# A change to a kernel

A Trainium2 kernel in raw Bass. Each change is traced through the code before it is run; then its result is given, and at the end why.

## The inputs

From the reference program:

~~~python
kernel_name = 'mk_gnn_preln_d1_gnn_r16_673c24'
~~~

The reference program's inputs, by name, type and shape:

~~~text
x: float32 [1024, 512]
src: int32 [16384]
dst: int32 [16384]
L0_gnn_cond: float32 [16, 256, 512]
L0_gnn_bn_w: float32 [512]
L0_gnn_bn_b: float32 [512]
L0_gnn_gcn_in_w: float32 [512, 512]
L0_gnn_gcn_in_b: float32 [512]
L0_gnn_gcn_out_w: float32 [512, 512]
L0_gnn_gcn_out_b: float32 [512]
L0_gnn_Wq: float32 [4, 512, 512]
L0_gnn_Wk: float32 [4, 512, 512]
L0_gnn_Wv: float32 [4, 512, 512]
L0_gnn_Wo: float32 [4, 512, 512]
L0_gnn_ln2_w: float32 [4, 512]
L0_gnn_ln2_b: float32 [4, 512]
L0_gnn_ln3_w: float32 [4, 512]
L0_gnn_ln3_b: float32 [4, 512]
L0_gnn_geglu_w: float32 [4, 512, 4096]
L0_gnn_geglu_b: float32 [4, 4096]
L0_gnn_ffo_w: float32 [4, 2048, 512]
L0_gnn_ffo_b: float32 [4, 512]
~~~

## The kernel

This version passes the check below. Parts that the changes do not touch are left out, as marked.

~~~python
import concourse.bass as bass
from concourse import mybir
from contextlib import ExitStack
def gnn_preln_kernel(
    nc: bass.Bass,
    x: bass.AP,
    src: bass.AP,
    dst: bass.AP,
    condT: bass.AP,
    pieces: bass.AP,
    cols: bass.AP,
    rows: bass.AP,
    out: bass.AP,
):
# ... lines 15 to 22 left out
    P = 128
    N, D = x.shape
    NT, KC = N // P, D // P
# ... lines 26 to 28 left out
    E = src.shape[0] * src.shape[1]
    CHUNKS = E // P
# ... lines 31 to 36 left out
    SETS = 2 * (MG - 1)
    A11, A12, A22, S1, S2, S3, S4 = range(7)
    A21 = S1
    DOWN_PIECE = [2, 6, 10, 14, 18, 22, 25, 28]
    AHEAD_PIECE = [5, 9, 13, 17, 21, 29, 30, 31]
    LOADS = (PIECES - SETS) // 2
    SET_PIECES = [DOWN_PIECE[q] + 1 + c for q in range(MG - 1) for c in range(2)]
    FIRST_ORDER = (0, 1, 2, 3, 8, 9, 4, 5, 6, 7)
    COL = {"bn_w": 0, "bn_b": 4, "ln2_w": 8, "ln2_b": 24, "ln3_w": 40, "ln3_b": 56, "geglu_b": 72}
    EPS = 1e-5
    FLUSHES = 3
    FLUSH = (CHUNKS + NT - 1) // FLUSHES
    SLOTS = CHUNKS + NT
# ... lines 50 to 55 stand in the diff
    FAR = 2.0 ** 14
    DECODE_AT = 11
    Q_SCALE = 0.125
    assert NT == GROUPS and L * 32 == 128 and FLUSH * FLUSHES == CHUNKS + NT - 1 and CHUNKS == P
    assert MID_LOW == MID_HIGH and FAR > 2 * DIGIT and FAR * (2 * P) < 2.0 ** 24
    assert (E + N) * (1 + 2.0 ** -8) < HEAVY * (PICKS - 1)
    assert P * SHIFT * MINUS == -(MID_LOW + DIGIT * MID_HIGH) and FLUSH * P + 1 <= 2 * MID_LOW + 1
    assert (FLUSH * P + 1) * DIGIT - DIGIT * MID_HIGH - MID_LOW < 2.0 ** 24 and MID_LOW + DIGIT * MID_HIGH < 2.0 ** 24
    with ExitStack() as ctx:
        def sb(name, shape, dt, where=ctx):
            return where.enter_context(nc.sbuf_tensor(name, shape, dt))
        def sem(name):
            return ctx.enter_context(nc.semaphore(name))
# ... lines 69 to 73 left out
        ident = sb("ident", [P, P], f32)
# ... lines 75 to 84 left out
        deg = sb("deg", [P, NT], f32)
# ... lines 86 to 91 left out
        index = sb("index", [P, 1], f32)
# ... lines 93 to 98 left out
        stairs = sb("stairs", [P, 33], f32)
# ... lines 100 to 102 left out
        def overlay(*uses):
            made = []
            for use in uses:
                with ExitStack() as where:
                    made.append([sb(*one, where) for one in use])
            big = max(sum(size(one) for one in use) for use in uses)
            ctx.enter_context(nc.sbuf_tensor(f"room_of_{uses[0][0][0]}", [P, big], mybir.dt.int8))
            return made
        def size(one):
            n = 2 if one[2] in (f16, i16) else 4
            for d in one[1][1:]:
# ... lines 114 to 119 left out
        (h,), (oh_s, oh_d, iota0, iota1, shift, minus, before, ones16, ind, ge, per_col, need_row), (_, raw0) = overlay(
            [("h", [P, NT, D], f32)],
            [("oh_s", [P, RING, P], f16), ("oh_d", [P, RING, HALF], f16), ("iota0", [P, SLOTS + 1], f16),
             ("iota1", [P, HALF], f16), ("shift", [P, HALF], f16), ("minus", [P, P], f16),
             ("before", [P, P], f16), ("ones16", [P, P], f16), ("ind", [P, NT, P], f16),
# ... lines 125 to 153 left out
        (d_low, d_high), (xs_hi,), (pe_, pn, z2, xT2_lo), (f0_hi, f0_lo) = overlay(
            [("d_low", [P, CHUNKS, 32], f16), ("d_high", [P, 32, CHUNKS], f16)],
# ... lines 156 to 163 left out
        (ends_i, low_i, pay, d5, chunk, lane, srt, bank_i), (pick0, lo_c0, xs_c0, later, ones_u), (
            qbd_hi, qbd_lo), (gel, ff) = overlay(
            [("ends_i", [P, 2, CHUNKS], i32), ("low_i", [P, CHUNKS], i32), ("pay", [P, 2, CHUNKS], f32),
             ("d5", [P, 2, CHUNKS], f16), ("chunk", [P, CHUNKS], f32),
             ("lane", [P, CHUNKS], f32), ("srt", [P, 4, SLOTS], f32), ("bank_i", [P, SLOTS], i32)],
            [("pick", [P, NT, PICKS], f32r), ("lo_c", [P, N], f32r), ("xs_c", [P, D], f32r), ("later", [P, P], f16),
             ("ones_u", [P, P], f16)],
            [("qbd_hi", [P, PAIRS, 2, P], f32r), ("qbd_lo", [P, PAIRS, 2, P], f32r)],
            [("gel", [P, 2, D], f32), ("ff", [P, 2, D], f32)])
        yT_hi = w_hi[:, 1:3].rearrange("p a c n -> p (a c n)").rearrange("p (k n) -> p k n", n=N)
        yT_lo = w_lo[:, 1:3].rearrange("p a c n -> p (a c n)").rearrange("p (k n) -> p k n", n=N)
        f_hi, f_lo = [f0_hi, f1_hi], [f0_lo, f1_lo]
        def yT_of(part, n):
            return (yT_hi, yT_lo)[part][:, n % KC, n // KC * HALF:(n // KC + 1) * HALF]
# ... lines 178 to 183 stand in the diff
        def halves(ap):
            return ap.rearrange("p (n two) -> p n two", two=2)
        def y_place(k):
            return x1[:, 2 * k:2 * k + 2, :].rearrange("p a n -> p (a n)")
        pay_word, lane_of = pay[:, 0, :], pay[:, 1, :]
        pay_half = halves(pay_word.bitcast(f16))
        minus_of = ends_i[:, :, :].rearrange("p a c -> p (a c)")[:, 0:SLOTS].bitcast(f32)
        def coded_by_scalar(j):
            return 0 < j % RING < RING - 1
        def batch_of(j):
            return [n for n in range(FLUSH * FLUSHES) if coded_by_scalar(n)
                    and (n // RING, n // FLUSH) == (j // RING, j // FLUSH)]
        def batches(f):
            made = [batch_of(j) for j in range(FLUSH * f, FLUSH * (f + 1)) if coded_by_scalar(j)]
            return [b for n, b in enumerate(made) if n == 0 or b != made[n - 1]]
        def batch_number(j):
            return sum(b[0] <= j for f in range(FLUSHES) for b in batches(f)) - 1
# ... lines 201 to 207 stand in the diff
            return (oh_s, oh_d) if j % (2 * RING) < RING else (oh_s2, oh_d2)
        def x_end(t):
            return (xs_a, xs_b)[t // (NT // 2)][:, t % (NT // 2), :]
        def z_end(t):
            if t < 4:
                return stage[:, t // 2, t % 2 * D:(t % 2 + 1) * D]
            return (gel, ff)[t // 6][:, t % 2, :]
        def flat(ap):
            return ap.rearrange("p a n -> p (a n)")
        def both_of(f, t):
            return (counts if f == 0 else dig_h)[:, t, 0:HALF].bitcast(i16)
        def low_of(f, t):
# ... lines 220 to 222 left out
        ps = ctx.enter_context(nc.psum_tensor("ps", [P, 8, 512], f32))
# ... lines 224 to 226 left out
        pos, chunk_up = ps[:, 7, 0:CHUNKS], ps[:, 7, CHUNKS:2 * CHUNKS]
# ... lines 228 to 234 left out
        raw_in = sem("raw_in")
        res_in = [sem("res_in0"), sem("res_in1")]
        at_out, low_out, low_in, out_done = sem("at_out"), sem("low_out"), sem("low_in"), sem("out_done")
        at_in = [sem(f"at_in{n}") for n in range(NT // 2)]
        waited = sem("waited")
        const_ok, iota_ok, before_ok = sem("const_ok"), sem("iota_ok"), sem("before_ok")
        ends_ok, ind_ok, d5_ok, pay_ok = sem("ends_ok"), sem("ind_ok"), sem("d5_ok"), sem("pay_ok")
        col_mm, col_ok, upto_ok, n_mm, need_ok = (sem("col_mm"), sem("col_ok"), sem("upto_ok"), sem("n_mm"),
                                                  sem("need_ok"))
        strip_ok, a_acc = sem("strip_ok"), sem("a_acc")
        start_mm, start_ok, rank_mm, pos_ok = sem("start_mm"), sem("start_ok"), sem("rank_mm"), sem("pos_ok")
        heavy_ok, order_mm, seat_ok, pick_ok, pick_mm, picked = (
# ... lines 247 to 253 stand in the diff
        x0_ok, x0_far, res_ok, x0_mm, x0T_ok = sem("x0_ok"), sem("x0_far"), sem("res_ok"), sem("x0_mm"), sem("x0T_ok")
        bn_ok, bnf_ok, y_far, y_hi, y_lo = sem("bn_ok"), sem("y_far"), sem("bnf_ok"), sem("y_hi"), sem("y_lo")
        c_hi, c_lo, c_near = sem("c_hi"), sem("c_lo"), sem("c_near")
# ... lines 257 to 263 stand in the diff
        k_mm, k_hi_ok, k_ok = sem("k_mm"), sem("k_hi_ok"), sem("k_ok")
        v_mm, v_hi_ok, v_ok = sem("v_mm"), sem("v_hi_ok"), sem("v_ok")
        s_mm, mx_ok, exp_ok, rinv_ok, pn_ok = (sem("s_mm"), sem("mx_ok"), sem("exp_ok"), sem("rinv_ok"),
                                               sem("pn_ok"))
        t_mm, pT_hi_ok, pT_ok, pv_mm = sem("t_mm"), sem("pT_hi_ok"), sem("pT_ok"), sem("pv_mm")
        z2_ok, t2_mm, full2_ok, x2_hi_ok, x2_ok = (sem("z2_ok"), sem("t2_mm"), sem("full2_ok"),
                                                   sem("x2_hi_ok"), sem("x2_ok"))
        q_mm, q_ok, qb_hi_ok, qb_ok, qb_zero = (sem("q_mm"), sem("q_ok"),
                                                       sem("qb_hi_ok"), sem("qb_ok"), sem("qb_zero"))
        o_part_ok = sem("o_part_ok")
        o_hi_ok, o_ok, wo_mm, h_att, z3_ok, h_bias = (sem("o_hi_ok"), sem("o_ok"), sem("wo_mm"),
                                                      sem("h_att"), sem("z3_ok"), sem("h_bias"))
        t3_mm, full3_ok, x3_hi_ok, x3_ok = sem("t3_mm"), sem("full3_ok"), sem("x3_hi_ok"), sem("x3_ok")
# ... lines 277 to 342 left out
        def _(sp):
# ... lines 344 to 350 left out
            def piece(n, slot, first=False):
                if not first:
                    sp.wait_ge(w_ok, n - 1)
# ... lines 354 to 360 left out
            sp.wait_ge(oh_used, CHUNKS + FLUSH * FLUSHES)
            sp.dma_start(raw0[:, :, :].rearrange("p a n -> p (a n)"), condT[0].rearrange("p k n -> p (k n)"))\
              .then_inc(raw_in, 16)
            sp.wait_ge(w_ok, 6)
# ... lines 365 to 370 left out
            sp.wait_ge(w_ok, FIRST_PIECES)
# ... lines 372 to 381 left out
            def layer(l, last=False):
                wait_apart(sp, w_ok, FIRST_PIECES + PIECES * l)
# ... lines 384 to 388 left out
                def load_piece(r, at):
                    sp.wait_ge(w_ok, FIRST_PIECES + PIECES * l + r - 1)
                    sp.dma_start(stage[:, r % 2, :], pieces[FIRST_PIECES + PIECES * l + at])                      .then_inc(stage_in[r % 2], 16)
# ... lines 392 to 395 left out
                def load_set(q, c):
                    r = set_piece(q, c)
                    place = stage[:, r % 2, :].rearrange("p (b k n) -> p b k n", b=4, k=2)
                    sp.wait_ge(w_ok, FIRST_PIECES + PIECES * l + r - 1)
# ... lines 400 to 414 left out
                sp.wait_ge(w_ok, FIRST_PIECES + PIECES * l + DOWN_PIECE[MG - 1] + 1)
# ... lines 416 to 433 left out
            sp.wait_ge(w_ok, FIRST_PIECES + PIECES * L)
            for half, buf in enumerate((xs_a, xs_b)):
# ... lines 436 to 446 left out
        def _(pool):
            pool.sem_inc(f_ok, 2)
            pool.sem_inc(x3_ok, 2)
            pool.memset(ident[:, :], 0.0).then_inc(const_ok, 1)
            pool.memset(mhalf[:, :], -0.5).then_inc(const_ok, 1)
            pool.wait_ge(const_ok, 2)
            pool.affine_select(out=ident[:, :], in_=ident[:, :], compare_op=ALU.not_equal, fill=1.0, base=0,
# ... lines 454 to 457 left out
            pool.iota(index[:, :], pattern=[[1, 1]], base=1, channel_multiplier=1,
# ... lines 459 to 461 left out
            pool.iota(steps[:, :], pattern=[[-2, 32]], base=1, channel_multiplier=0,
                      allow_small_or_imprecise_dtypes=True).then_inc(steps_ok, 1)
            pool.memset(shift[:, :], SHIFT).then_inc(const_ok, 1)
            pool.memset(minus[:, :], MINUS).then_inc(const_ok, 1)
            pool.iota(seats[:, :], pattern=[[1, PICKS]], base=1, channel_multiplier=0,
                      allow_small_or_imprecise_dtypes=True).then_inc(iota_ok, 1)
            pool.memset(ones_u[:, :], 1.0).then_inc(const_ok, 1)
            pool.memset(digit_c[:, :], DIGIT).then_inc(far_ok, 1)
            def rsqrt(k):
                pool.wait_ge(ln, 3 * k + 3)
                pool.tensor_tensor(rstd[:, :], veps[:, :], mhalf[:, 0:1], ALU.pow).then_inc(rs, 1)
            def w_low(n, slot, hi, lo):
                pool.wait_ge(w_hi_ok, n + 1)
                pool.tensor_tensor(lo, stage[:, slot, :], bits(hi), ALU.subtract).then_inc(w_ok, 1)
            pool.wait_ge(d5_ok, 1)
# ... lines 477 to 483 stand in the diff
                pool.tensor_scalar(x_veps[:, part], x_mv[:, part, 1], EPS, None, ALU.add).then_inc(x_rs, 1)
                pool.wait_ge(x_rs, 4 * half + 1)
                pool.tensor_tensor(x_rstd[:, part], x_veps[:, part], mhalf[:, part], ALU.pow).then_inc(x_rs, 1)
                pool.wait_ge(x_rs, 4 * half + 2)
                pool.tensor_tensor(x_nm[:, part], x_mv[:, part, 0], x_rstd[:, part], ALU.mult).then_inc(x_rs, 1)
                pool.wait_ge(x_rs, 4 * half + 3)
                pool.tensor_scalar(x_nm[:, part], x_nm[:, part], -1.0, None, ALU.mult).then_inc(x_rs, 1)
                if half == 0:
                    w_low(0, 0, attn_place(0, 0, 0), attn_place(1, 0, 0))
            pool.wait_ge(b_ln, 2 * KC)
            pool.tensor_scalar(x_veps[:, 0:KC], x_mv[:, 0:KC, 1], EPS, None, ALU.add).then_inc(b_rs, 1)
            pool.wait_ge(b_rs, 1)
            pool.tensor_tensor(x_veps[:, KC:2 * KC], x_veps[:, 0:KC], mhalf[:, 0:KC], ALU.pow).then_inc(b_rs, 1)
            pool.wait_ge(deg_ok, 1)
            pool.tensor_tensor(dinv[:, :], deg[:, :], mhalf[:, :], ALU.pow).then_inc(dinv_ok, 1)
# ... lines 499 to 520 left out
            for l in range(L):
# ... lines 522 to 560 left out
                def set_low(q, c):
# ... lines 562 to 570 left out
                    if full_set:
                        pool.tensor_tensor(lo[:, A21, :], stage[:, r % 2, 0:256], bits(hi[:, A21, :]),
                                           ALU.subtract).then_inc(w_ok, 1)
                    else:
                        pool.tensor_tensor(lo[:, 3:7, :], sums_s[:, :, :], bits(hi[:, 3:7, :]),
                                           ALU.subtract).then_inc(w_ok, 1)
# ... lines 577 to 613 left out
        def _(act):
# ... lines 615 to 622 left out
            act.activation(deg[:, :], ps[:, 0, 0:NT], ACT.Copy).then_inc(col_ok, 1)
            act.wait_ge(col_ok, 2)
            act.wait_ge(before_ok, 1)
            for b in range(NT):
                last = act.activation(upto[:, b, :], before[:, :], ACT.Identity, scale=deg[:, b:b + 1])
# ... lines 628 to 636 left out
            def d_apart(first, end):
                for v in range(first, end):
                    last = act.activation(d_high[:, v, :], d5[:, 1, :], ACT.Sign, scale=2.0, bias=steps[:, v:v + 1])
                last.then_inc(d_apart_ok, 1)
            act.wait_ge(d5_ok, 1)
            act.wait_ge(steps_ok, 1)
# ... lines 643 to 647 left out
            def x0T_of(t):
                act.wait_ge(x0_mm, t + 1)
                act.activation(x0T[:, :, t * P:(t + 1) * P],
                               ps[:, 4 + t % 4, :].rearrange("p (k n) -> p k n", n=P), ACT.Relu)\
                    .then_inc(x0T_ok, 1)
# ... lines 653 to 669 left out
            def signs(first, end):
                for c in range(first, end):
                    if not stair_by_vector(c):
                        sign(c)
            for n in range(2):
                w_high(n, n, attn_place(0, 0, n))
            for t in range(4):
                z1_of(t)
            act.wait_ge(iota_ok, 1)
            act.wait_ge(pos_ok, 4)
            signs(0, 8)
            for t in range(4):
                x0T_of(t)
            for t in range(4, NT):
                x0T_of(t)
            d_apart(18, 32)
            signs(8, G_FIRST + 1)
            for k in range(KC):
# ... lines 688 to 696 stand in the diff
            def a_digits(f):
                def cut_at(t):
                    if f == 2:
                        act.wait_ge(a_acc, t + 1)
                    act.activation(high_of(f, t), ps[:, t, :], ACT.Copy, scale=1 / DIGIT).then_inc(a_digit, 1)
                def high(t):
                    act.wait_ge(a_dec, t + 1)
                    act.activation(at_hi[:, t, :], at16[:, t, :], ACT.Copy, bias=FLUSHES * MID_LOW,
                                   accum_out=rows_sum[:, t:t + 1]).then_inc(a_hi, 1)
                act.wait_ge(oh_used, CHUNKS + FLUSH * (f + 1))
                for t in range(NT):
                    cut_at(t)
# ... lines 709 to 724 left out
            def code_weigh(batch):
                first, end, n = batch[0], batch[-1] + 1, batch_number(batch[0])
                if end > 2 * RING:
                    act.wait_ge(oh_used, CHUNKS + end - 2 * RING)
                act.wait_ge(apart_ok, apart_by_scalar(end - 1))
                act.activation(ring_of(first)[0][:, first % RING:first % RING + end - first, :],
                               far[:, n % 2, 0:end - first, :], ACT.Relu, scale=-1.0, bias=digit_c[:, 0:1])\
# ... lines 732 to 757 left out
            for l in range(L):
# ... lines 759 to 904 left out
                def blocks_high(q, c):
# ... lines 906 to 909 left out
                    elif q > 1:
                        act.wait_ge(block_mm, 7 * (short_set(l, q - 1, c) + 1))
                    elif c:
# ... lines 913 to 1020 left out
        def _(dve):
            dve.sem_inc(o_part_ok, 2)
            dve.sem_inc(h_att, 1)
            def norm_stats(k, parts):
                for n, part in enumerate(parts):
# ... lines 1026 to 1038 left out
            dve.tensor_scalar(before[:, :], iota1[:, 0:P], index[:, 0:1], None, ALU.is_gt).then_inc(before_ok, 1)
            dve.tensor_scalar(later[:, :], iota1[:, 0:P], index[:, 0:1], None, ALU.is_gt).then_inc(before_ok, 1)
# ... lines 1041 to 1046 left out
            for b in range(NT):
                last = dve.tensor_scalar(ind[:, b, :], blk_i, float(b), None, ALU.is_equal)
# ... lines 1049 to 1051 left out
            dve.tensor_scalar(pay_half[:, :, 1], ends_i[:, 1, :], 1.0, -0.5, ALU.add, ALU.mult).then_inc(pay_ok, 1)
            dve.tensor_scalar(pay_half[:, :, 0], low_i[:, :], -0.5, None, ALU.mult).then_inc(pay_ok, 1)
# ... lines 1054 to 1066 left out
            dve.tensor_scalar(start_c[:, :], ps[:, 1, NT:2 * NT], float(P), (P - 1) / 2, ALU.mult, ALU.subtract)\
# ... lines 1068 to 1071 left out
            for b in range(NT):
                last = dve.scalar_tensor_tensor(pos_in[:, b, :], ps[:, 2 + b // 4, b % 4 * P:(b % 4 + 1) * P],
                                                start_c[:, b:b + 1], ind[:, b, :], ALU.add, ALU.mult)
# ... lines 1075 to 1078 left out
            dve.tensor_scalar(chunk_up, pos, 1.0 / P, ROUND, ALU.mult, ALU.add).then_inc(pos_ok, 1)
# ... lines 1080 to 1082 left out
            dve.scalar_tensor_tensor(lane[:, :], chunk[:, :], -float(P), pos, ALU.mult, ALU.add).then_inc(pos_ok, 1)
            def strips():
                dve.memset(strip[:, 0:3 * P], 0.0).then_inc(strip_ok, 1)
                dve.tensor_scalar(strip[:, 3 * P:], iota1[:, :], index[:, 0:1], None, ALU.is_equal).then_inc(strip_ok, 1)
                dve.tensor_scalar(one_of[1], iota1[:, 0:P], index[:, 0:1], DIGIT, ALU.is_equal, ALU.mult)\
                    .then_inc(strip_ok, 1)
            def z1_by_vector(t):
                dve.wait_ge(x_rs, 8)
                dve.tensor_scalar(z1[:, t, :], x1[:, t, :], x_rstd[:, t:t + 1], x_nm[:, t:t + 1], ALU.mult, ALU.add)\
                    .then_inc(x0_far, 1)
            def batch_stats(half):
                dve.wait_ge(x0T_ok, NT // 2 * (half + 1))
                for k in range(KC):
                    last = dve.bn_stats(x_stats[:, 2 * k + half, :], x0T[:, k, half * HALF:(half + 1) * HALF])
                last.then_inc(b_ln, KC // 2)
                if half:
                    dve.wait_ge(b_ln, KC)
                    for k in range(KC):
                        dve.bn_aggr(x_mv[:, k, :], x_stats[:, 2 * k:2 * k + 2, :].rearrange("p a s -> p (a s)"))\
                            .then_inc(b_ln, 1)
            def batch_scale():
                dve.wait_ge(b_rs, 2)
                dve.wait_ge(cols_in, 16)
                sc, sh = bn[:, 0:KC], bn[:, KC:2 * KC]
                dve.tensor_tensor(sc, x_veps[:, KC:2 * KC], cols_sb[:, COL["bn_w"]:COL["bn_w"] + KC], ALU.mult)\
                    .then_inc(bn_ok, 1)
                dve.wait_ge(bn_ok, 1)
                dve.tensor_tensor(sh, x_mv[:, 0:KC, 0], sc, ALU.mult).then_inc(bn_ok, 1)
                dve.wait_ge(bn_ok, 2)
                dve.tensor_tensor(sh, cols_sb[:, COL["bn_b"]:COL["bn_b"] + KC], sh, ALU.subtract).then_inc(bn_ok, 1)
            def scatter(c):
                if c >= RING:
                    dve.wait_ge(oh_used, c - RING + 1)
                if stair_by_vector(c):
                    dve.tensor_scalar(oh_d[:, c % RING, 0:SLOTS + 1], iota0[:, :], chunk[:, c:c + 1], 2.0,
                                      ALU.is_lt, ALU.mult)
                dve.tensor_scalar(oh_d[:, c % RING, 2 * P:4 * P].bitcast(f32), lane_of, lane[:, c:c + 1],
                                  pay_word[:, c:c + 1], ALU.is_equal, ALU.mult).then_inc(oh_ok, 1)
            def cond_low(n, slot, part, raw):
                wait_apart(dve, c_hi, 2 * n + part + 1)
                place = slice(2 * part, 2 * part + 2)
                dve.tensor_tensor(cond_lo[slot][:, place, :].rearrange("p k n -> p (k n)"), raw[:, part, :],
                                  bits(cond_hi[slot][:, place, :].rearrange("p k n -> p (k n)")), ALU.subtract)\
                    .then_inc(c_lo, 1)
            def xs_low(t):
                dve.wait_ge(xs_hi_ok, t + 1)
                dve.scalar_tensor_tensor(xs_lo[:, t, :], ps[:, 4 + t % 4, :], dinv[:, t:t + 1], bits(xs_hi[:, t, :]),
                                         ALU.mult, ALU.subtract).then_inc(xs_lo_ok, 1)
            def first_w_low(n):
                dve.wait_ge(w_hi_ok, n + 1)
# ... lines 1133 to 1141 stand in the diff
                    .then_inc(bnf_ok, 1)
            def y_low(k):
                if k < 2:
                    dve.wait_ge(bnf_ok, k + 1)
                else:
                    dve.wait_ge(y_far, k - 1)
                dve.wait_ge(y_hi, k + 1)
                dve.tensor_tensor(yT_lo[:, k, :], y_place(k), bits(yT_hi[:, k, :]), ALU.subtract).then_inc(y_lo, 1)
            def scatters(first, end):
                for c in range(first, end):
                    scatter(c)
            x_stats_of(1)
            dve.wait_ge(pay_ok, 3)
            dve.wait_ge(pos_ok, 5)
# ... lines 1156 to 1185 stand in the diff
                        .then_inc(ge_ok, 1)
                if c == 64:
# ... lines 1188 to 1195 stand in the diff
            dve.tensor_copy(to, ps[:, 0, 0:SLOTS]).then_inc(srt_ok, 1)
            dve.tensor_copy(of, ps[:, 1, 0:SLOTS]).then_inc(srt_ok, 1)
            dve.wait_ge(srt_ok, 2)
            dve.tensor_tensor(to_1, ps[:, 0, 1:SLOTS + 1], to, ALU.subtract).then_inc(srt_ok, 1)
            dve.tensor_tensor(of, ps[:, 1, 1:SLOTS + 1], of, ALU.subtract).then_inc(srt_ok, 1)
            dve.wait_ge(srt_ok, 4)
            dve.tensor_scalar(upper, to_1, HALF + 1.0, None, ALU.is_ge).then_inc(srt_ok, 1)
            dve.tensor_scalar(w, to_1, 1.0, None, ALU.is_ge).then_inc(srt_ok, 1)
            dve.tensor_scalar(minus_of, of, -FAR, DIGIT, ALU.mult, ALU.add).then_inc(srt_ok, 1)
            dve.wait_ge(srt_ok, 6)
            dve.scalar_tensor_tensor(to, upper, -float(HALF), to_1, ALU.mult, ALU.add).then_inc(srt_ok, 1)
            dve.scalar_tensor_tensor(w, upper, DIGIT - 1.0, w, ALU.mult, ALU.add).then_inc(srt_ok, 1)
            dve.wait_ge(srt_ok, 9)
            dve.tensor_tensor(minus_of, minus_of, w, ALU.subtract).then_inc(srt_ok, 1)
            def one_hots(j):
                n, slot = CHUNKS + j, j % RING
# ... lines 1212 to 1214 left out
                if not coded_by_scalar(j):
                    dve.tensor_scalar(s_place[:, slot, :], iota0[:, 0:P], of[:, j:j + 1], w[:, j:j + 1],
                                      ALU.is_equal, ALU.mult)
                dve.tensor_scalar(d_place[:, slot, :], iota1[:, :], to[:, j:j + 1], None, ALU.is_equal)\
                    .then_inc(oh_ok, 1)
            def take_low(f, t):
                dve.wait_ge(a_digit, NT * f + t + 1)
                dve.scalar_tensor_tensor(low_of(f, t), high_of(f, t), -DIGIT, ps[:, t, :],
                                         ALU.mult, ALU.add).then_inc(a_low, 1)
# ... lines 1224 to 1234 left out
            for j in range(FLUSH * FLUSHES):
                one_hots(j)
                if j == 1:
                    xs_low(NT - 1)
# ... lines 1239 to 1244 left out
            def pick_rows():
                dve.wait_ge(seat_ok, 1)
                dve.wait_ge(iota_ok, 4)
                dve.tensor_tensor(pick[0][:, :, :], seats[:, :].unsqueeze(1).broadcast_to([P, NT, PICKS]),
                                  seat[:, :].unsqueeze(2).broadcast_to([P, NT, PICKS]), ALU.is_equal)\
# ... lines 1250 to 1274 left out
            dve.scalar_tensor_tensor(seat[:, :], ps[:, NT - 1, 0:NT], 1.0, heavy[:, :], ALU.add, ALU.mult)\
# ... lines 1276 to 1284 left out
            def gcn_out(use, t):
                if use:
                    dve.wait_ge(g_mm, NT + t + 1)
                    dve.wait_ge(x1_ok, NT + t + 1)
                    dve.scalar_tensor_tensor(h[:, t, :], ps[:, t, :], dinv[:, t:t + 1], z_end(t),
                                             ALU.mult, ALU.add).then_inc(res_ok, 1)
                else:
                    dve.wait_ge(agg_mm, t + 1)
                    dve.scalar_tensor_tensor(h[:, t, :], ps[:, t, :], dinv[:, t:t + 1], bias_row[:, :],
                                             ALU.mult, ALU.add).then_inc(gcn_ok, 1)
            def hs_low(t):
                dve.wait_ge(xs_hi_ok, NT + TAIL_ORDER.index(t) + 1)
                dve.scalar_tensor_tensor(hs_lo[:, t, :], h[:, t, :], dinv[:, t:t + 1], bits(xs_hi[:, t, :]),
                                         ALU.mult, ALU.subtract).then_inc(xs_lo_ok, 1)
            def y_end_low(n):
                dve.wait_ge(y_hi, KC + n + 1)
                dve.tensor_tensor(yT_of(1, n), ps[:, n, :], bits(yT_of(0, n)), ALU.subtract).then_inc(y_lo, 1)
            def gcn_end():
# ... lines 1303 to 1312 left out
                dve.wait_ge(w_ok, FIRST_PIECES + PIECES * L)
# ... lines 1314 to 1317 left out
            def z2_of(g, k, place=z2):
                norm_wait(k)
                dve.tensor_scalar(place[:, :], h[:, g, :], mv[:, 0:1], rstd[:, 0:1],
                                  ALU.subtract, ALU.mult).then_inc(z2_ok, 1)
# ... lines 1322 to 1332 left out
            def first_z2(use, tiles):
                if tiles[0] == 0:
                    dve.wait_ge(first_rs, use + 1)
                for t in tiles:
                    dve.tensor_scalar(z2_first[t], h[:, t, :], first_mv[:, t, 0:1], first_rstd[:, t:t + 1],
                                      ALU.subtract, ALU.mult).then_inc(z2_ok, 1)
# ... lines 1339 to 1359 left out
            for l in range(L):
# ... lines 1361 to 1369 left out
                def first_x2_full(k):
                    wait_apart(dve, t2_mm, 2 * FIRST * l + k + 1)
                    dve.tensor_scalar(z3[:, k, :], ps[:, FIRST_BANK[k], :],
                                      cols_sb[:, bass.ds(COL["ln2_w"] + KC * l + k, 1)],
                                      cols_sb[:, bass.ds(COL["ln2_b"] + KC * l + k, 1)],
                                      ALU.mult, ALU.add).then_inc(full2_ok, 1)
# ... lines 1376 to 1380 left out
                def x2_full(t):
                    dve.wait_ge(t2_mm, 2 * FIRST * l + FIRST + t + 1)
                    for k in range(KC):
                        last = dve.tensor_scalar(full[:, 0, k * P:(k + 1) * P], ps[:, X_BANK, k * P:(k + 1) * P],
                                                 cols_sb[:, bass.ds(COL["ln2_w"] + KC * l + k, 1)],
                                                 cols_sb[:, bass.ds(COL["ln2_b"] + KC * l + k, 1)],
                                                 ALU.mult, ALU.add)
# ... lines 1388 to 1414 left out
                def softmax(u):
# ... lines 1416 to 1418 left out
                    for b in range(2):
                        last = dve.tensor_scalar(pn[:, b, :], pe_[:, b, :], rinv[:, b:b + 1], None, ALU.mult)
# ... lines 1421 to 1467 left out
                def z3_of(g, k):
                    norm_wait(k)
                    dve.tensor_scalar(z3[:, g, :], h[:, g, :], mv[:, 0:1], rstd[:, 0:1],
                                      ALU.subtract, ALU.mult).then_inc(z3_ok, 1)
# ... lines 1472 to 1476 left out
                def up_low(r):
                    n = FIRST_PIECES + PIECES * l + r
                    wait_apart(dve, w_hi_ok, n + 1)
                    dve.tensor_tensor(up_place(1, 0, r), stage[:, r, :], bits(up_place(0, 0, r)), ALU.subtract)\
                        .then_inc(w_ok, 1)
# ... lines 1482 to 1525 left out
                def mlp_step(s):
# ... lines 1527 to 1529 left out
                    dve.scalar_tensor_tensor(ff[:, s % 2, :], ps[:, step_bank(0, 0, s, 0), :], value_bias(0, s % 2),
                                             gel[:, s % 2, :], ALU.add, ALU.mult).then_inc(ff_ok, 1)
# ... lines 1532 to 1547 left out
                def weight_sums(q, c):
# ... lines 1549 to 1553 left out
                    dve.wait_ge(w_ok, FIRST_PIECES + PIECES * l + before_it + 1)
# ... lines 1555 to 1572 left out
                def set_last(q, c):
# ... lines 1574 to 1581 left out
                    dve.tensor_tensor(ff[:, 0, :], ps[:, z, :], gel[:, 0, :], ALU.mult).then_inc(ff_ok, 1)
# ... lines 1583 to 1586 left out
                    dve.scalar_tensor_tensor(ff[:, 1, :], ps[:, x, :], value_bias(q, c), gel[:, 1, :],
                                             ALU.add, ALU.mult).then_inc(ff_ok, 1)
                def full_set(e):
# ... lines 1590 to 1593 left out
                    dve.scalar_tensor_tensor(ff[:, e, :], ps[:, (z, x)[e], :], value_bias(1, 0), gel[:, e, :],
                                             ALU.add, ALU.mult).then_inc(ff_ok, 1)
# ... lines 1596 to 1633 left out
                for q in range(1, MG):
# ... lines 1635 to 1644 left out
                    elif l < L - 1:
# ... lines 1646 to 1649 left out
                if l < L - 1:
                    r = AHEAD_PIECE[MG - 1]
                    wait_apart(dve, w_hi_ok, FIRST_PIECES + PIECES * l + r + 1)
                    dve.tensor_tensor(attn_place(1, 3, 1), stage[:, r % 2, :], bits(attn_place(0, 3, 1)),
                                      ALU.subtract).then_inc(w_ok, 1)
# ... lines 1655 to 1657 left out
        def _(pe):
            def product(bank, steps, first=True, last=True):
                n = len(steps)
                for i, (l_hi, l_lo, r_hi, r_lo) in enumerate(steps):
                    pe.matmul(bank, l_hi, r_hi, start=(first and i == 0), stop=False)
                    pe.matmul(bank, l_hi, r_lo, start=False, stop=False)
                    end = pe.matmul(bank, l_lo, r_hi, start=False, stop=(last and i == n - 1))
                return end
            pe.wait_ge(const_ok, 4)
            pe.wait_ge(ind_ok, 1)
            for b in range(NT):
                last = pe.matmul(ps[:, 0, b:b + 1], ind[:, b, :], ones16[:, 0:1], start=True, stop=True)
            last.then_inc(col_mm, 1)
            def x_transpose(t):
                if t < 4:
                    pe.wait_ge(x0_ok, t + 1)
                else:
                    pe.wait_ge(x0_far, t - 3)
                    pe.wait_ge(x0T_ok, t - 3)
                for k in range(KC):
                    last = pe.transpose(ps[:, 4 + t % 4, k * P:(k + 1) * P], z1[:, t, k * P:(k + 1) * P], ident[:, :])
# ... lines 1679 to 1683 left out
            for half in range(2):
                part = slice(4 * half, 4 * half + 4)
                pe.matmul(ps[:, 2 + half, :], before[:, :], ind[:, part, :].rearrange("p b n -> p (b n)"),
# ... lines 1687 to 1694 left out
            def g_product(t, bank, ks=range(KC)):
                r = slice(t * P, (t + 1) * P)
                last = product(ps[:, bank, :], [(yT_hi[:, k, r], yT_lo[:, k, r], w_hi[:, 0, k, :], w_lo[:, 0, k, :])
                                                for k in ks], ks.start == 0, ks.stop == KC)
                if ks.stop == KC:
                    last.then_inc(g_mm, 1)
            for t in range(4):
                if t == 3:
                    pe.wait_ge(pos_ok, 5)
                x_transpose(t)
            for c in range(CHUNKS):
                pe.wait_ge(sign_ok, stairs_by_scalar(c))
                pe.wait_ge(oh_ok, c + 1)
                codes = halves(oh_d[:, c % RING, 2 * P:4 * P])
                for a in range(2):
                    last = pe.matmul(ps[:, a, 0:SLOTS + 1], codes[:, :, 1 - a], oh_d[:, c % RING, 0:SLOTS + 1],
                                     start=(c == 0), stop=(c == CHUNKS - 1))
                last.then_inc(oh_used, 1)
# ... lines 1713 to 1739 stand in the diff
                    if f:
                        pe.wait_ge(a_low, NT * f - NT + t + 1)
                    elif t >= 4:
                        pe.wait_ge(xs_lo_ok, t + 1)
                    pe.matmul(ps[:, t, :], minus[:, :], shift[:, :], start=True, stop=(f > 0))
                    if f == 0:
                        at = 3 * P - t % 4 * P
                        pe.matmul(ps[:, t, :], one_of[t // 4], strip[:, at:at + HALF], start=False, stop=True)
            pe.wait_ge(srt_ok, 9)
            pe.wait_ge(strip_ok, 3)
            pe.wait_ge(deg_ok, 1)
            pe.wait_ge(bank_ok, 1)
            pe.wait_ge(const_ok, 6)
            for j in range(FLUSH * FLUSHES):
                if j % FLUSH == 0:
                    open_sums(j // FLUSH)
                if j % RING == 0:
                    _, at = nc.values_load_multi_w_load_instructions(
                        bank_i[0:1, j:j + RING], engines=[mybir.EngineType.PE], min_val=0, max_val=N // P * HALF - HALF,
                        skip_runtime_bounds_check_because="a count of blocks, 1 to 8, times 512 less 512")
                n, slot = CHUNKS + j, j % RING
# ... lines 1761 to 1764 left out
                pe.matmul(sums[:, bass.ds(at[j % RING], HALF)], s_place[:, slot, :], d_place[:, slot, :],
                          start=False, stop=False, skip_group_check=True).then_inc(oh_used, 1)
            def aggregate():
                spare = NT - 1
                early = 5
                def one(s, t):
# ... lines 1771 to 1774 left out
                def half(t, which):
                    for s in range(which * NT // 2, (which + 1) * NT // 2):
                        last = one(s, t)
# ... lines 1778 to 1808 left out
                for s, tiles in ((0, range(0, 6)), (1, range(0, 6)), (0, range(6, spare)), (1, range(6, spare)),
# ... lines 1810 to 1813 left out
                    for t in tiles:
                        if s == 0:
                            free(t)
                        one(s, t)
# ... lines 1818 to 1834 left out
            for l in range(L):
# ... lines 1836 to 1857 left out
                def p_transpose(u):
                    pe.wait_ge(pn_ok, u + 1)
                    for b in range(2):
                        for c in range(2):
                            i = 2 * b + c
                            last = pe.transpose(ps[:, T_BANK, i * P:(i + 1) * P], pn[:, b, c * P:(c + 1) * P],
                                                ident[:, :])
# ... lines 1865 to 1881 left out
                def first_t2():
# ... lines 1883 to 1887 left out
                    for k in range(KC):
                        for t in range(FIRST):
                            last = pe.transpose(ps[:, FIRST_BANK[k], t * P:(t + 1) * P],
                                                z2_first[t][:, k * P:(k + 1) * P], ident[:, :])
                        last.then_inc(t2_mm, 1)
                def t2(t):
                    pe.wait_ge(z2_ok, 2 * FIRST * l + FIRST + t + 1)
                    for k in range(KC):
                        last = pe.transpose(ps[:, X_BANK, k * P:(k + 1) * P], z2[:, k * P:(k + 1) * P], ident[:, :])
# ... lines 1897 to 1908 left out
                def wo_product(g):
                    pe.wait_ge(o_ok, g + 1)
                    if g == GROUPS * l:
                        pe.wait_ge(w_ok, PIECES * l + FIRST_PIECES)
                    product(ps[:, Y_BANK, :], [(oT_hi[:, p, :], oT_lo[:, p, :], w_hi[:, 3, p, :], w_lo[:, 3, p, :])
                                               for p in range(PAIRS)]).then_inc(wo_mm, 1)
                def t3(t):
# ... lines 1916 to 1918 left out
                    for k in range(KC):
                        last = pe.transpose(ps[:, T3_BANK[t], k * P:(k + 1) * P], z3[:, t, k * P:(k + 1) * P],
                                            ident[:, :])
# ... lines 1922 to 1949 left out
                def full_product():
                    x, y, z, v = set_banks(1, 0)
                    pe.wait_ge(w_ok, FIRST_PIECES + PIECES * l + set_piece(1, 0) + 1)
# ... lines 1953 to 1960 left out
                def set_product(q, c):
# ... lines 1962 to 1966 left out
                    pe.wait_ge(w_ok, FIRST_PIECES + PIECES * l + set_piece(q, c) + 1)
                    if q == 1:
                        pe.wait_ge(ff_ok, 32 * l + 4)
                    elif (q, c) == (2, 0):
# ... lines 1971 to 1989 left out
                def unit(u, g, p, par, t, last=False, first=False, opens_last=False):
# ... lines 1991 to 1996 left out
                    if p == 3 and last:
                        pe.wait_ge(w_ok, FIRST_PIECES + PIECES * l + 2)
# ... lines 1999 to 2038 left out
                pe.wait_ge(w_ok, PIECES * l + FIRST_PIECES - (2 if l else 0))
# ... lines 2040 to 2058 left out
                def down_product(q):
                    pe.wait_ge(w_ok, FIRST_PIECES + PIECES * l + DOWN_PIECE[q] + 1)
# ... lines 2061 to 2063 left out
                    for t in range(NT):
                        if q == MG - 1 and t < 4:
                            pe.wait_ge(h_ffo, 64 * l + 8 * q - 3 + t)
                        elif q < MG - 1 and t == 4:
# ... lines 2068 to 2101 left out
            def scaled(s, part):
                pe.wait_ge((xs_hi_ok, xs_lo_ok)[part], NT + TAIL_ORDER.index(s) + 1)
# ... lines 2104 to 2109 left out
            for banks in (range(KC), range(KC, spare)):
                for s in early:
                    pe.wait_ge(at_in[early.index(s) // 2], 16)
# ... lines 2113 to 2127 left out
            for s in late:
                pe.wait_ge(at_in[NT // 4 + late.index(s) // 2], 16)
# ... lines 2130 to 2143 left out
            pe.wait_ge(w_ok, FIRST_PIECES + PIECES * L)
            for t in range(NT):
                pe.wait_ge(y_lo, KC + (t // KC + 1) * KC)
                g_product(t, t)
def _arrays(inputs):
    import numpy as np
    a = {n.replace("L0_gnn_", ""): np.asarray(v) for n, v in inputs.items()}
    D = a["x"].shape[1]
    P, L = 128, a["Wq"].shape[0]
# ... lines 2153 to 2169 left out
def kernel(**inputs):
# ... lines 2171 to 2175 left out
    for name, a in _arrays(inputs).items():
# ... lines 2177 to 2184 left out
~~~

## The check

Each version is built for the chip and then run in the instruction-level simulator with its race detector on. The run must end, and the outputs must be finite and agree with the reference within bounds. A version can fail by a data race, a semaphore race, a deadlock, NaN or inf, wrong values, a read of memory that it has not written, or a refusal by the build. The simulator fills memory that was never written with NaN and refuses most reads of bytes that still belong to an earlier tile.

## Change 1, to the kernel above

~~~diff
--- before.py
+++ after.py
@@ -50,6 +50,10 @@
     RING = 8
     HEAVY, PICKS = 1024.0, 32
     G_FIRST, G_STEP = 15, 14
+    OPEN_KS, OPEN_TILES = 2, 4
+    G_GROUPS = [(t, k) for t in range(8) for k in range(4) if t >= OPEN_TILES or k >= OPEN_KS]
+    G_AT = {G_FIRST + 1 + 9 * n // 2: one for n, one in enumerate(G_GROUPS)}
+    G_DONE = [at for at, (t, k) in G_AT.items() if k == 3]
     DIGIT, MID_LOW, MID_HIGH = 5776.0, 2880.0, 2880.0
     SHIFT, MINUS = 545.0, -238.5
     ROUND = 1.5 * 2.0 ** 23
@@ -178,6 +182,7 @@
         pos_in = dig_h[:, 0:2, :].rearrange("p a (c n) -> p (a c) n", n=P)
         strip = ind[:, :, :].rearrange("p b n -> p (b n)")[:, 0:HALF + 3 * P]
         one_of = [ind[:, 3, :], ind[:, 7, :]]
+        stairs_of = ind[:, 0:2, :].rearrange("p b n -> p (b n)").bitcast(f32)
         upto = dig_l[:, 0, :].bitcast(f16).rearrange("p (b n) -> p b n", n=P)
         d5_i = dig_l[:, 1, 0:2 * CHUNKS].bitcast(i32).rearrange("p (a n) -> p a n", a=2)
         blk_i = dig_l[:, 2, 0:CHUNKS].bitcast(i32)
@@ -201,7 +206,7 @@
         def apart_by_scalar(j):
             return sum(coded_by_scalar(n) for n in range(j + 1))
         def stair_by_vector(c):
-            return c > G_FIRST and (c - G_FIRST) % (G_STEP // 2) == 0
+            return c > G_FIRST and (c - G_FIRST) % G_STEP == 0
         def stairs_by_scalar(c):
             return sum(not stair_by_vector(n) for n in range(c + 1))
         def ring_of(j):
@@ -247,7 +252,7 @@
             sem("heavy_ok"), sem("order_mm"), sem("seat_ok"), sem("pick_ok"), sem("pick_mm"), sem("picked"))
         code_ok, far_ok, apart_ok = sem("code_ok"), sem("far_ok"), sem("apart_ok")
         ge_ok, ge_mm, bank_ok, srt_ok = sem("ge_ok"), sem("ge_mm"), sem("bank_ok"), sem("srt_ok")
-        d_apart_ok, steps_ok, stairs_ok, d_low_ok, d_oh_ok, b_ln, b_rs = sem("d_apart_ok"), sem("steps_ok"), sem("stairs_ok"), sem("d_low_ok"), sem("d_oh_ok"), sem("b_ln"), sem("b_rs")
+        d_apart_ok, steps_ok, stairs_ok, d_oh_ok, b_ln, b_rs = sem("d_apart_ok"), sem("steps_ok"), sem("stairs_ok"), sem("d_oh_ok"), sem("b_ln"), sem("b_rs")
         ln, first_ln = sem("ln"), sem("first_ln")
         rs, first_rs = sem("rs"), sem("first_rs")
         x_ln, x_rs, x1_ok, x_end_ok = sem("x_ln"), sem("x_rs"), sem("x1_ok"), sem("x_end_ok")
@@ -257,7 +262,7 @@
         oh_ok, sign_ok, oh_used, a_hi, a_lo = sem("oh_ok"), sem("sign_ok"), sem("oh_used"), sem("a_hi"), sem("a_lo")
         a_digit, a_low, a_dec = sem("a_digit"), sem("a_low"), sem("a_dec")
         agg_half = sem("agg_half")
-        deg_mm, deg_ok, dinv_ok = sem("deg_mm"), sem("deg_ok"), sem("dinv_ok")
+        deg_mm, fold_ok, deg_ok, dinv_ok = sem("deg_mm"), sem("fold_ok"), sem("deg_ok"), sem("dinv_ok")
         g_mm, xs_hi_ok, xs_lo_ok, agg_mm, gcn_ok = (
             sem("g_mm"), sem("xs_hi_ok"), sem("xs_lo_ok"), sem("agg_mm"), sem("gcn_ok"))
         w_hi_ok, w_ok = sem("w_hi_ok"), sem("w_ok")
@@ -477,7 +482,7 @@
             pool.wait_ge(iota_ok, 1)
             pool.tensor_tensor(d_low[:, :, :], d5[:, 0, :].unsqueeze(2).broadcast_to([P, CHUNKS, 32]),
                                iota0[:, 0:32].unsqueeze(1).broadcast_to([P, CHUNKS, 32]),
-                               ALU.subtract).then_inc(d_low_ok, 1)
+                               ALU.is_equal).then_inc(d_oh_ok, 1)
             for half in range(2):
                 part = slice(half * NT // 2, (half + 1) * NT // 2)
                 pool.wait_ge(x_ln, NT * half + NT)
@@ -688,9 +693,11 @@
                 if k >= 2:
                     y_by_scalar(k)
                 y_high(k)
+            at = G_FIRST + 1
             for t in range(NT):
-                first = G_FIRST + 1 + G_STEP * t
-                signs(first, min(first + G_STEP, CHUNKS))
+                end = G_DONE[t] + 6 if t < NT - 1 else CHUNKS
+                signs(at, end)
+                at = end
                 if t == 0:
                     act.wait_ge(dinv_ok, 1)
                 xs_high(t)
@@ -1133,9 +1140,6 @@
                 which = max(FIRST_ORDER[n] - 2, 0) // 2
                 dve.tensor_tensor(attn_place(1, which, n % 2), stage[:, n % 2, :], bits(attn_place(0, which, n % 2)),
                                   ALU.subtract).then_inc(w_ok, 1)
-            def low_equal():
-                dve.wait_ge(d_low_ok, 1)
-                dve.tensor_scalar(d_low[:, :, :], d_low[:, :, :], 0.0, None, ALU.is_equal).then_inc(d_oh_ok, 1)
             def y_of(k):
                 dve.wait_ge(bn_ok, 3)
                 dve.tensor_scalar(y_place(k), x0T[:, k, :], bn[:, k:k + 1], bn[:, KC + k:KC + k + 1], ALU.mult, ALU.add)\
@@ -1156,30 +1160,30 @@
             scatters(0, 8)
             for t in range(4, NT):
                 z1_by_vector(t)
-            low_equal()
             batch_stats(0)
             batch_stats(1)
             scatters(8, G_FIRST + 1)
             batch_scale()
             for k in range(2):
                 y_of(k)
-            for k in range(2):
-                y_low(k)
+            y_low(0)
+            dve.wait_ge(deg_mm, 1)
+            dve.tensor_copy(stairs_of, ps[:, 2, 0:P]).then_inc(fold_ok, 1)
+            y_low(1)
             dve.wait_ge(w_ok, 1)
             first_w_low(1)
-            for k in range(2, KC):
-                y_low(k)
+            y_low(2)
+            dve.wait_ge(deg_mm, 2)
+            dve.tensor_scalar(stairs[0:32, 0:32], ps[0:32, 2, P:P + 32], 0.5, None, ALU.mult).then_inc(stairs_ok, 1)
+            dve.tensor_scalar(stairs[0:32, 32:33], ps[0:32, 2, P:P + 1], -0.5, None, ALU.mult).then_inc(stairs_ok, 1)
+            dve.wait_ge(stairs_ok, 2)
+            for q in range(4):
+                last = dve.scalar_tensor_tensor(deg[32 * q:32 * q + 32, :], stairs[0:32, q:32:4], 1.0,
+                                                stairs[0:32, q + 1:33:4], ALU.add, ALU.subtract)
+            last.then_inc(deg_ok, 1)
+            y_low(3)
             for c in range(G_FIRST + 1, CHUNKS):
                 scatter(c)
-                if c == G_FIRST + 6:
-                    dve.wait_ge(deg_mm, 1)
-                    dve.tensor_scalar(stairs[0:32, 0:32], ps[0:32, 2, 0:32], 0.5, None, ALU.mult).then_inc(stairs_ok, 1)
-                    dve.tensor_scalar(stairs[0:32, 32:33], ps[0:32, 2, 0:1], -0.5, None, ALU.mult).then_inc(stairs_ok, 1)
-                    dve.wait_ge(stairs_ok, 2)
-                    for q in range(4):
-                        last = dve.scalar_tensor_tensor(deg[32 * q:32 * q + 32, :], stairs[0:32, q:32:4], 1.0,
-                                                        stairs[0:32, q + 1:33:4], ALU.add, ALU.subtract)
-                    last.then_inc(deg_ok, 1)
                 if c == 40:
                     strips()
                     dve.tensor_scalar(ge[0:NT, :], iota0[0:NT, 0:SLOTS], first_c[0:NT, 0:1], None, ALU.is_ge)\
@@ -1188,8 +1192,8 @@
                     dve.wait_ge(ge_mm, 1)
                     dve.tensor_scalar(bank_i[0:1, :], ps[0:1, 3, 0:SLOTS], float(HALF), -float(HALF),
                                       ALU.mult, ALU.add).then_inc(bank_ok, 1)
-                if c in range(G_FIRST + G_STEP + 4, CHUNKS, G_STEP):
-                    xs_low((c - G_FIRST - G_STEP - 4) // G_STEP)
+                if c - 9 in G_DONE:
+                    xs_low(G_DONE.index(c - 9))
             to, of, w, upper = (srt[:, n, :] for n in range(4))
             to_1 = pay[:, :, :].rearrange("p a c -> p (a c)")[:, 0:SLOTS]
             dve.wait_ge(oh_used, CHUNKS)
@@ -1713,27 +1717,36 @@
                 if c == 7:
                     for t in range(4, NT):
                         x_transpose(t)
-                if c == G_FIRST:
                     pe.wait_ge(d_oh_ok, 1)
                     pe.wait_ge(d_apart_ok, 2)
-                    for e in range(CHUNKS):
-                        last = pe.matmul(ps[0:32, 2, 0:32], d_low[:, e, :], d_high[:, :, e], start=(e == 0),
-                                         stop=(e == CHUNKS - 1))
+                    for e in range(0, CHUNKS, 4):
+                        last = pe.matmul(ps[:, 2, 0:P], d_low[:, e:e + 4, :].rearrange("p c v -> p (c v)"),
+                                         d_high[:, :, e:e + 4], start=(e == 0), stop=(e == CHUNKS - 4))
                     last.then_inc(deg_mm, 1)
+                if c == G_FIRST:
+                    pe.wait_ge(w_ok, 1)
+                    pe.wait_ge(x0T_ok, NT)
+                    for k in range(OPEN_KS):
+                        pe.wait_ge(y_lo, k + 1)
+                        for t in range(OPEN_TILES):
+                            g_product(t, 4 + t, range(k, k + 1))
+                        if k == 0:
+                            pe.wait_ge(fold_ok, 1)
+                            for n in range(4):
+                                last = pe.matmul(ps[0:32, 2, P:P + 32], ident[:, 32 * n:32 * n + 32], stairs_of[:, n::4],
+                                                 start=(n == 0), stop=(n == 3))
+                            last.then_inc(deg_mm, 1)
                 if c == 48:
                     pe.wait_ge(ge_ok, 1)
                     pe.matmul(ps[0:1, 3, 0:SLOTS], ones16[0:NT, 0:1], ge[0:NT, :], start=True, stop=True)\
                         .then_inc(ge_mm, 1)
-                if c in range(G_FIRST, G_FIRST + G_STEP * NT, G_STEP):
-                    t = (c - G_FIRST) // G_STEP
-                    if t == 0:
-                        pe.wait_ge(y_lo, KC)
+                if c in G_AT:
+                    t, k = G_AT[c]
+                    if t < OPEN_TILES:
+                        pe.wait_ge(y_lo, k + 1)
                         pe.wait_ge(w_ok, 2)
-                        pe.wait_ge(x0T_ok, NT)
-                    if t >= 4:
+                    elif k == 0:
                         pe.wait_ge(xs_lo_ok, t - 3)
-                if 0 <= c - G_FIRST < G_STEP * NT and (c - G_FIRST) % G_STEP < 3 * KC and (c - G_FIRST) % G_STEP % 3 == 0:
-                    t, k = (c - G_FIRST) // G_STEP, (c - G_FIRST) % G_STEP // 3
                     g_product(t, 4 + t % 4, range(k, k + 1))
             def open_sums(f):
                 for t in range(NT):
~~~

### Trace

1. Hunks in order.
 - Constants: adds OPEN_KS, OPEN_TILES, G_GROUPS, G_AT and G_DONE.
 - Views: `stairs_of`, an f32 view of `ind[:, 0:2, :]`.
 - `stair_by_vector`: period 14 instead of 7.
 - Semaphores: d_low_ok goes, fold_ok comes.
 - Pool: writes the one-hot `d_low` by `is_equal` and increments d_oh_ok.
 - Activation: `signs` ranges cut by G_DONE.
 - DVE: `low_equal` removed; y_low split around a PSUM copy and the degree block; xs_low moved.
 - PE: degree matmuls at c == 7, four chunks at a time; opening g products and a fold at c == 15; remaining g products by G_AT.

2. Tables. G_GROUPS has t=0..3 with k=2,3 (8 entries) and t=4..7 with k=0..3 (16), so 24. The keys `16 + 9*n//2` run 16, 20, 25, 29, 34, 38, 43, 47, 52, ..., 119. All are distinct and below 128. G_DONE = 20, 29, 38, 47, 65, 83, 101, 119. Together with the opening k=0,1 for t=0..3, every (t,k) is multiplied once, k ascending.

3. Pool `is_equal`. Inputs are f16 SBUF `d5` and `iota0`, output f16 SBUF, with no PSUM. Is equality by subtraction and test against 0 the same? Yes, for small integers. The Trainium skill does not list which comparison operators Pool's tensor_tensor takes, so this remains a small build risk. The wait removed with low_equal also ordered Pool's read of d5 ahead of DVE. PE now waits `d_oh_ok, 1` before the degree matmuls, and DVE waits deg_mm, so that order survives. d_oh_ok has one printed increment.

4. Degree matmul arithmetic. lhsT `d_low[:, e:e+4, :]` flattens contiguously to 128 columns (c,v). rhs `d_high[:, :, e:e+4]` is [P,32,4], 128 columns ordered 4u+c'. The output is 128 partitions by 128 fp32 columns, 512 bytes in bank 2. The last trip is e=124, where `stop` holds. The useful blocks are c=c': partition 32c+v, column 4u+c. The output is written flat while rhs has two free dims; the counts agree at 128, and no printed line shows a builder check that demands equal rank.

5. Fold. For n, `ident[:, 32n:32n+32]` selects partition 32n+v, and `stairs_of[:, n::4]` takes columns n+4u, 32 of them (last is n+124, at most 127). The sum over n is the old [v,u] table. Both operands are f32, K=128, M=32, and values are integers of at most 16384. Results go to columns P:P+32, which is what `ps[0:32, 2, P:P + 32]` and `P:P + 1` read. Stairs and deg formulas are otherwise unchanged.

6. Bits in bank 2. The fold's start clears bits of quadrant 0 of the whole bank, including columns 0:P. Is that old group still open? It ended at e=124, and its data was copied out before `fold_ok`. PE waits fold_ok 1, so nothing accumulates onto the cleared area and the copy cannot collide with the fold. DVE reads the fold after deg_mm 2; PE's next bank-2 write is open_sums, behind `pe.wait_ge(deg_ok, 1)`.

7. Bank 2 at c == 7 instead of 15. Rank results in banks 2 and 3 are read by DVE for pos_in. PE waits `oh_ok, c + 1` = 8 here, and those scatters sit behind `dve.wait_ge(pos_ok, 5)`, so the DVE reads are over.

8. `stairs_of` bytes: 256 f16 = 512 bytes = 128 f32, blocks 0 and 1 of ind. Earlier readers are the column and rank matmuls and pos_in; all precede the pos result. Later writer: `dve.memset(strip[:, 0:3 * P]...)` at c == 40. PE's fold read must be over, and DVE waited deg_mm 2 long before. Is the f32 view aligned? iota0 ahead of ind is 137*2 = 274 bytes, so the start depends on allocation padding. Allocation is said to pad SBUF to 32 bytes for pool tiles; this is not settled by a printed line.

9. c == 7 for deadlock. PE increments oh_used to 8, does x_transpose(4..7), then waits d_apart_ok 2. Activation does signs(0,8), x0T_of(0..7), then d_apart(18,32). x0T_of(7) needs x0_mm 8, issued before PE's new wait. x_transpose(4) needs x0_far 1 from DVE, which comes after scatters(0,8). Those slots have no ring wait. DVE's scatters 8..15 need oh_used 1..8, all given. It closes.

10. c == 15. PE waits w_ok 1 (Pool's w_low(0)), x0T_ok 8, y_lo 1, then products into banks 4 to 7, then fold_ok 1. DVE order: y_low(0), wait deg_mm 1, copy/fold_ok, y_low(1), w_ok 1, first_w_low(1), y_low(2), wait deg_mm 2. The fold needs only y_low(0) and the copy. After it PE needs y_lo 2, already on its way. Hence no cycle. DVE's w_ok increment follows its own wait on 1, so value 1 can only be Pool's. The four bank groups each start once at k=0 and stay open in separate banks. The first w piece should hold k=0,1: the lines of attn_place are left out, but its [P,1024] stage piece is two rows of 512.

11. DVE then writes deg and increments deg_ok; Pool forms dinv. Activation writes signs 16..25, then waits dinv_ok. sign(25) needs the slot of chunk 17, which PE frees after scatter(17); y_low(3) stands before those scatters and needs only y_hi 4 from Activation, which precedes the signs. xs_hi overlays d_low, but its first write follows dinv_ok, hence deg_mm, hence all reads of d_low and d_high.

12. Steady part. t=0: g_mm 1 at PE c=20; signs reach 25, so PE is fed; xs_low(0) after scatter(29). PE's (4,0) is at c=52 and waits xs_lo_ok 1. t=5: c=70 against xs_low(1) after 38. t=6: 88 against 47. t=7: 106 against 56. t=4 done at 65, Activation signed through 70, xs_low(4) after 74. xs_low(6) after 110; xs_low(7) would be 128, out of range, and `if j == 1: xs_low(NT - 1)` does it. Activation's last signs(107,128) come before xs_high(7), whose g_mm 8 is at 119. For t<4 the first remaining product waits y_lo 3 and w_ok 2, the next y_lo 4. Bank 4 is rewritten only after xs_low(0), which itself waits for xs_high(0), so all three engines are ordered.

13. Stair split: vector makes 29, 43, ..., 127. Both `signs` and PE's `stairs_by_scalar(c)` count from the same function. The ranges 16-26-35-44-53-71-89-107-128 are contiguous.

14. Weighing: counts, arithmetic, banks and waits agree. Remaining doubts are build rules: Pool comparison, the two-dim rhs against a flat output, and the alignment of the bitcast. The riskiest new access is the reuse of ind blocks 0 and 1 for `stairs_of`, closed against strips by `dve.wait_ge(deg_mm, 2)`. The forecast is that the version passes.

Verdict before the run: it passes the check (chance of passing: 80 in 100).

### Result

The version was refused by the build.

~~~text
AssertionError: tensor_tensor on nc.gpsimd: is_equal with in0 dt.float16, in1 dt.float16 and out dt.float16 has no Pool-engine datapath: with a floating-point out the Pool engine runs only pow, or add, subtract and mult on floating-point inputs (neuron-cc: NCC_IBIR766 "the Pool engine only supports pow/add/subtract/mult for float TensorTensor", or NCC_IXCG966 / NCC_IXCG083 when in0 is a 32- or 64-bit integer); use nc.vector.tensor_tensor
  line 2195, in kernel: gnn_preln_kernel(nc, *args)
  line 451, in gnn_preln_kernel: @block.gpsimd
  line 483, in _: pool.tensor_tensor(d_low[:, :, :], d5[:, 0, :].unsqueeze(2).broadcast_to([P, CHUNKS, 32]),
~~~

## Trying a fix

Step 3 left this as a build risk: at line 483 Pool's `tensor_tensor` has `is_equal` with float16 inputs and output, which has no Pool datapath. The subtraction is allowed on Pool; the comparison with zero must run on DVE before PE reads `d_low`.

~~~diff
--- before.py
+++ after.py
@@ -483,5 +483,5 @@
             pool.tensor_tensor(d_low[:, :, :], d5[:, 0, :].unsqueeze(2).broadcast_to([P, CHUNKS, 32]),
                                iota0[:, 0:32].unsqueeze(1).broadcast_to([P, CHUNKS, 32]),
-                               ALU.is_equal).then_inc(d_oh_ok, 1)
+                               ALU.subtract).then_inc(d_oh_ok, 1)
             for half in range(2):
                 part = slice(half * NT // 2, (half + 1) * NT // 2)
@@ -1161,4 +1161,6 @@
             for t in range(4, NT):
                 z1_by_vector(t)
+            dve.wait_ge(d_oh_ok, 1)
+            dve.tensor_scalar(d_low[:, :, :], d_low[:, :, :], 0.0, None, ALU.is_equal).then_inc(d_oh_ok, 1)
             batch_stats(0)
             batch_stats(1)
@@ -1718,5 +1720,5 @@
                     for t in range(4, NT):
                         x_transpose(t)
-                    pe.wait_ge(d_oh_ok, 1)
+                    pe.wait_ge(d_oh_ok, 2)
                     pe.wait_ge(d_apart_ok, 2)
                     for e in range(0, CHUNKS, 4):
~~~

Both instructions have the form that the passing kernel built. Pool raises `d_oh_ok` to 1, DVE waits and raises it to 2, and PE waits for 2, so no semaphore is added. DVE reaches the comparison without needing PE beyond its wait at c == 7, so no cycle arises. The build stopped early: the rank of the degree matmul's operands, the `stairs_of` view and the new orderings are still untested, and they carry the remaining risk. Chance of passing: 77 in 100.

The patched version passed the check.

The run confirms the repair for the simulator; the patched version was not run on a chip. The patch removes the instruction that the build refused. The words "must run on DVE" state the choice made here and not the rule: the message bars the comparison only as a Pool `tensor_tensor`, and itself names `nc.vector.tensor_tensor`, which was not tried. The patch gives up the one-pass one-hot on Pool: DVE goes over `d_low` again. The rest of the change stays, and no second fault showed.

## Why change 1 failed

Whether a Pool `tensor_tensor` takes an ALU operator goes by the operator together with the dtypes. The builder's rule, which the message gives, leaves comparisons out of a Pool `tensor_tensor` with a floating-point output, whatever the waits around it. Before the change these lines kept to the rule: Pool wrote only the difference, and DVE's `low_equal` turned it into the one-hot.

On a chip. The build refuses this version, so no program exists and nothing reaches a chip.

The trace in hindsight. Step 3 went wrong. It met the exact line and called the operator "a small build risk", but it checked the values and the waits and took the operator's legality on Pool as probable. Step 14 listed the doubt again, yet named the reuse of `ind` as the riskiest new access and forecast a pass. The printed float `pool.tensor_tensor` calls of the kernel use `pow`, `mult` or `subtract`, while `pick_rows` does its `is_equal` between two tensors on `dve`. The earlier code also split this one job over two engines, at the cost of a semaphore and a pass over `d_low`. That split was a sign that the direct form might be unavailable.

The other build doubts, the two-dim rhs against a flat output and the bitcast's alignment, are in the patched version too, which built.

The recounted tables and waits of steps 2, 10, 12 and 13 hold. Step 11 says that `y_low(3)` "needs only y_hi 4", while the code also makes it wait for `y_far` 2; that wait is older than the change and did no harm.

To carry over. When a change gives a Pool `tensor_tensor` a new ALU operator, check that operator with its input and output dtypes against what the builder accepts there; with a float output, this build took only pow, or add, subtract and mult on float inputs. If old code splits one operation over two engines, ask what forced the split before merging it.
